# A change to a kernel

A Trainium2 kernel in raw Bass. Each change is traced through the code before it is run; then its result is given, and at the end why.

## The inputs

From the reference program:

~~~python
kernel_name = 'mk_gnn_resnorm_d2_gnn_r8_1fa59f'
~~~

The reference program's inputs, by name, type and shape:

~~~text
x: float32 [6250, 128]
src: int32 [100000]
dst: int32 [100000]
edge_attr_128: float32 [100000, 128]
edge_weight: float32 [100000]
L0_gnn_W1: float32 [128, 128]
L0_gnn_b1: float32 [128]
L0_gnn_W2: float32 [128, 128]
L0_gnn_b2: float32 [128]
L1_gnn_fc_w: float32 [128, 128]
L1_gnn_fc_r_w: float32 [128, 128]
L1_gnn_attn_w: float32 [1, 384]
L1_gnn_loop_w: float32 [128, 128]
~~~

## The kernel

This version passes the check below. Parts that the changes do not touch are left out, as marked.

~~~python
import concourse.bass as bass
from concourse import mybir
from contextlib import ExitStack
FP32 = mybir.dt.float32
BF16 = mybir.dt.bfloat16
I32 = mybir.dt.int32
ALU = mybir.AluOpType
ACT = mybir.ActivationFunctionType
AX = mybir.AxisListType
N, E, D = 6250, 100000, 128
P = 128
W = 128
GT = 8
GE = GT * P
G = -(-E // GE)
# ... lines 16 to 37 stand in the diff
        def sb(name, shape, dt=FP32):
            return ctx.enter_context(nc.sbuf_tensor(name, shape, dt))
        def sem(name):
# ... lines 41 to 47 stand in the diff
        rank_d = scratch("rank_d", (TP * P,), BF16)
        basef_d = scratch("basef_d", (EB * 16,))
        basei_d = scratch("basei_d", (EB * 16,), I32)
        s1_d = scratch("s1_d", (3, NB * P), BF16)
        e_d = scratch("e_d", (TP * P,))
        al_d = scratch("al_d", (E,))
        iota_i = sb("iota_i", [P, P], I32)
        pidx_i = sb("pidx_i", [P, 1], I32)
        iota = sb("iota", [P, P])
        iota_h = sb("iota_h", [P, P], BF16)
        pidx = sb("pidx", [P, 1])
# ... lines 59 to 62 left out
        acc = sb("acc", [P, 2, NA])
        rows = acc[:, 1, 0:NB * D].rearrange("p (b d) -> p b d", d=D)
        erow = acc[:, 1, 0:7 * TP].rearrange("p (a b t) -> p a b t", a=7, t=P)
        srcR, dstR, loI = (erow[:, k].bitcast(I32) for k in range(3))
        ewR, rowF = erow[:, 3], erow[:, 4:7]
        s1P = acc[:, 1, 0:NA // 2].bitcast(BF16)
        loH = sb("loH", [P, EB, P], BF16)
        lin = acc[0:LP, 0, 0:6 * LW].rearrange("p (k j) -> p k j", k=6)
# ... lines 71 to 98 stand in the diff
        xsb = sb("xsb", [P, NB, D])
        x2T = sb("x2T", [P, NA])
        deg3 = x2T[0:3, :]
        dinv = sb("dinv", [P, NB])
        dtmp = sb("dtmp", [P, 2, NB])
        rh = sb("rh", [P, 2, GT, D])
# ... lines 105 to 107 left out
        loB, rankB = (rhH[:, k * 2 * GE:(k + 1) * 2 * GE].rearrange("p (a n) -> p a n", a=2) for k in range(2))
        S1 = S[:, :, :, :].rearrange("p a t w -> p (a t w)")
        ohL, ohR = (S1.bitcast(BF16)[:, k * 2 * GE:(k + 1) * 2 * GE].rearrange("p (a n) -> p a n", a=2) for k in range(2))
# ... lines 111 to 123 left out
        mv = sb("mv", [P, NC, 2])
        sd = sb("sd", [P, NC])
# ... lines 126 to 132 stand in the diff
        ps = [ctx.enter_context(nc.psum_tensor(f"ps{k}", [P, 512], FP32)) for k in range(8)]
        sems = {}
        def s(name):
# ... lines 136 to 145 stand in the diff
            return ap[first * P:(first + n) * P].rearrange("(t p) -> t p", p=P)
# ... lines 147 to 159 stand in the diff
                sp.dma_start(tile[p0:p1, j0:j1], dst[e0:e0 + n].rearrange("(p j) -> p j", p=p1 - p0)
                             ).then_inc(s("lin_loaded"), 16)
            for b in range(0, NB - 1, 8):
                sp.dma_start(xsb[:, b:b + 8, :], x[b * P:(b + 8) * P, :].rearrange("(b p) d -> p b d", p=P)
                             ).then_inc(s("x_loaded"), 16)
            sp.dma_start(xsb[0:NLAST, NB - 1, :], x[(NB - 1) * P:N, :]).then_inc(s("x_loaded"), 16)
            for dram, tile in ((W1, w1), (W2, w2), (fc_w, fcw), (fc_r_w, fcrw), (loop_w, lw)):
                sp.dma_start(tile[:, :], dram[:, :]).then_inc(s("weights_loaded"), 16)
# ... lines 168 to 171 left out
            sp.wait_ge(s("base_made"), 2)
            sp.dma_start(basef_d.rearrange("(a g) -> a g", g=16), base7[:, :]).then_inc(s("base_stored"), 16)
            sp.dma_start(basei_d.rearrange("(a g) -> a g", g=16), base7i[:, :]).then_inc(s("base_stored"), 16)
# ... lines 175 to 178 left out
            sp.wait_ge(s("lo_made"), 1)
            sp.dma_start(lo_d.rearrange("(b t p) -> t b p", t=P, p=P), loH[:, :, :]).then_inc(s("lo_stored"), 16)
            sp.wait_ge(s("rank_rows"), 2)
            sp.dma_start(rank_d.rearrange("(b t p) -> t b p", t=P, p=P), loH[:, :, :]).then_inc(s("lo_stored"), 16)
            def store_chunks(table, made, stored, rows=rows):
                with sp.Fori(0, NCH) as c:
# ... lines 185 to 239 stand in the diff
                             xsb[:, bass.ds(c * NC, NC), :]).then_inc(s("out_stored"), 16)
            sp.wait_ge(s("out_made"), NCH + 1)
            sp.dma_start(out[(NCH - 1) * NC * P:(NB - 1) * P, :].rearrange("(b p) d -> p b d", p=P),
                         xsb[:, (NCH - 1) * NC:NB - 1, :]).then_inc(s("out_stored"), 16)
            sp.dma_start(out[(NB - 1) * P:N, :], xsb[0:NLAST, NB - 1, :]).then_inc(s("out_stored"), 16)
# ... lines 245 to 253 stand in the diff
            nc.gpsimd.iota(iota_i[:, :], [[1, P]], base=0, channel_multiplier=0).then_inc(s("iota_made"), 1)
            nc.gpsimd.iota(pidx_i[:, :], [[1, 1]], base=0, channel_multiplier=1).then_inc(s("iota_made"), 1)
            nc.gpsimd.memset(acc[:, 0, NB * P:NA], 0.0).then_inc(s("tails_set"), 1)
            nc.gpsimd.memset(x2T[:, :], 0.0).then_inc(s("tails_set"), 1)
# ... lines 258 to 280 stand in the diff
            pe.wait_ge(s("ident_made"), 1)
            def rows_to_cols(tile, ready, count):
                nonlocal nbatch
                pe.wait_ge(ready, count)
                for h in range(2):
                    if nbatch >= 2:
                        pe.wait_ge(s("cols_copied"), nbatch - 1)
                    n = min(4, EB - 4 * h)
                    for b in range(n):
# ... lines 290 to 301 stand in the diff
            nc.tensor.matmul(ps[3][:, 2 * P:3 * P], fcw[:, :], lw[:, :], start=True, stop=True)
            nc.tensor.transpose(ps[3][:, 3 * P:3 * P + 3], aw3[:, :], ident[0:3, 0:3]).then_inc(s("wprod"), 1)
# ... lines 304 to 307 left out
            for h in range(2):
                pe.wait_ge(s("cols_copied"), nbatch - 1)
# ... lines 310 to 322 left out
            pe.wait_ge(s("deg_state"), G + 1)
# ... lines 324 to 327 left out
            for c in range(NCH):
                pe.wait_ge(s("x1_made"), c + 1)
                for b in range(NC):
                    if b % 4 == 0:
                        pe.wait_ge(s("x1_evac"), c * 2 + (b // 4 + 1))
                    last = nc.tensor.transpose(ps[b // 4][:, (b % 4) * P:(b % 4 + 1) * P],
# ... lines 334 to 351 stand in the diff
            def layer(weight, ready, count, made, evac, turned, psA, rows=rows):
# ... lines 353 to 368 left out
            layer(w2, s("acc_added"), 2 * G + 2, s("x2_made"), s("x2_evac"), s("x2_turned"), (s("l2_free"), s("l2_prod")), xsb)
            pe.wait_ge(s("x2_evac"), 2 * NCH + 2)
# ... lines 371 to 377 stand in the diff
            pe.wait_ge(s("s1_loaded"), 16)
            with pe.Fori(0, G // 2) as i:
                for j in range(2):
                    b = pe.value_load(base_row[0:1, bass.ds(i * 2 + j, 1)], min_val=0, max_val=N - 1)
# ... lines 382 to 400 stand in the diff
                for b in range(n):
                    last = nc.tensor.transpose(ps[h][:, b * P:(b + 1) * P], eC[:, (4 * h + b) * P:(4 * h + b + 1) * P], ident[:, :])
                last.then_inc(s("e_turned"), 1)
            for n in range(4):
                pe.wait_ge(s("ends_made"), n + 1)
                nc.tensor.transpose(ps[6][0:1, 0:LP], lend[0:LP, 0:1], ident[0:LP, 0:LP])
                nc.tensor.transpose(ps[6][0:1, P:P + LP], lend[0:LP, 1:2], ident[0:LP, 0:LP]).then_inc(s("ends_turned"), 1)
                pe.wait_ge(s("carry_made"), n + 1)
                off = 2 if n % 2 else 0
                nc.tensor.transpose(ps[7][0:LP, 0:1], lcar[0:1, off:off + LP], ident[0:1, 0:1]).then_inc(s("carry_turned"), 1)
            pe.wait_ge(s("alpha_loaded"), 16 * (EB + 1))
# ... lines 412 to 417 left out
            pe.wait_ge(s("acc_added"), 3 * G + 3)
# ... lines 419 to 427 left out
        def _(act):
            act.wait_ge(s("deg_clamped"), 1)
            nc.scalar.activation(dtmp[:, 0, :], dtmp[:, 0, :], ACT.Sqrt).then_inc(s("deg_root"), 1)
            def evacuate(turned, count, evac, dest, col0, ready=None):
                with act.Fori(0, NCH) as c:
                    for h in range(2):
                        n = 4 if h == 0 else NC - 4
                        act.wait_ge(turned, c * 2 + (h + 1 + count))
                        act.sem_inc(s("act_passed"))
# ... lines 437 to 442 stand in the diff
                    act.wait_ge(s("l2_free"), c * NC + (b + 4))
# ... lines 444 to 446 left out
                for h in range(2):
                    n = 4 if h == 0 else NC - 4
                    act.wait_ge(s("x2_turned"), c * 2 + (h + 1))
# ... lines 450 to 457 stand in the diff
        @block.vector
        def _(dve):
            v = nc.vector
            steps = [0]
            def link(ins):
                steps[0] += 1
                ins.then_inc(s("dve_step"), 1)
                dve.wait_ge(s("dve_step"), steps[0])
            dve.wait_ge(s("iota_made"), 2)
            link(v.tensor_copy(pidx[:, :], pidx_i[:, :]))
            v.tensor_copy(iota_h[:, :], iota_i[:, :])
# ... lines 469 to 487 stand in the diff
                    n = min(4, EB - 4 * h) * P
                    ncol[0] += 1
# ... lines 490 to 501 stand in the diff
            link(v.tensor_copy(ewP[:, :, 1], split_tmp))
            link(v.tensor_tensor(split_tmp, split_tmp, ewP[:, :, 1], ALU.subtract))
# ... lines 504 to 519 left out
            v.tensor_copy(a2B[:, :], awT[:, 2:3].broadcast_to([P, P])).then_inc(s("awT_copied"), 1)
# ... lines 521 to 523 left out
            dve.wait_ge(s("lo_stored"), 16)
            for h in range(2):
                ncol[0] += 1
                n = min(4, EB - 4 * h)
                dve.wait_ge(s("cols_ready"), ncol[0])
# ... lines 529 to 532 left out
            def deg_onehot(q, slot):
                v.tensor_copy(ewS[:, slot, :, :], ewP[:, ecols(q), :])
                for k in range(GT):
# ... lines 536 to 542 stand in the diff
                    deg_onehot(i * 2 + (j + 1), (j + 1) % 2)
                    b = dve.value_load(base_row[0:1, bass.ds(i * 2 + j, 1)], min_val=0, max_val=N - 1)
# ... lines 545 to 547 left out
                    ins = v.tensor_tensor(win, ps[5 + j][0:3, 0:W], win, ALU.add)
# ... lines 549 to 551 left out
            v.tensor_scalar(dtmp[:, 0, :], dinv[:, :], 1e-30, None, ALU.max).then_inc(s("deg_clamped"), 1)
# ... lines 553 to 557 left out
            dve.sem_inc(s("x1_evac"), 2)
            with dve.Fori(0, NCH) as c:
                for b in range(NC):
# ... lines 561 to 566 stand in the diff
                    last = v.tensor_scalar(S[:, slot, k, :], iota[:, :], rankC[:, col], wcols[:, col], ALU.is_equal, ALU.mult)
                last.then_inc(s("S_built"), 1)
            def edge_pass(p, wcols, extra=None):
# ... lines 570 to 594 stand in the diff
                    dve.wait_ge(s("l1_prod"), c * NC + (b + 1))
                    v.scalar_tensor_tensor(u[:, b, :], ps[4 + b % 4][:, 0:D], dinv[:, col], b1B[:, :], ALU.mult, ALU.add
                                           ).then_inc(s("l1_free"), 1)
                for b in range(NC):
                    dve.wait_ge(s("l1_free"), c * NC + (b + 4))
# ... lines 600 to 606 stand in the diff
                                                  accum_out=t2C[:, bass.ds(q * GT + k, 1)])
                last.then_inc(s("rh_dotted"), 1)
            dve.wait_ge(s("h1_evac"), 2 * NCH + 2)
            dve.sem_inc(s("acc_added"), 1)
            edge_pass(1, ewC, dots)
            dve.wait_ge(s("acc_added"), 2 * G + 2)
            dve.sem_inc(s("l2_free"), 3)
            dve.sem_inc(s("x2_evac"), 2)
            dve.wait_ge(s("h1_stored"), 16 * NCH)
            with dve.Fori(0, NCH) as c:
                for b in range(NC):
                    col = bass.ds(c * NC + b, 1)
# ... lines 619 to 621 left out
                for b in range(NC):
                    dve.wait_ge(s("l2_sigm"), c * NC + (b + 1))
                    v.tensor_tensor(u[:, b, :], u[:, b, :], xsb[:, c * NC + b, :], ALU.add).then_inc(s("l2_res"), 1)
# ... lines 625 to 628 left out
                dve.sem_inc(s("dve_passed"))
# ... lines 630 to 634 left out
                dve.wait_ge(s("l2_rs"), c + 1)
# ... lines 636 to 647 stand in the diff
            link(v.tensor_copy(s1f[:, 0:NB], score[:, :, 1]))
            split3(s1p, s1f[:, 0:NB], dtmp[:, 0, :])
            split3(tab, tabf[:, :], dtmp[:, 1, :])
            dve.wait_ge(s("s1_turned"), 1)
            v.tensor_copy(s1rows[:, :, :], ps[1][0:NB, 0:3 * 64].bitcast(BF16).rearrange("a (k p) -> a k p", k=3)
                          ).then_inc(s("s1_rows"), 1)
# ... lines 654 to 680 stand in the diff
            for h in range(2):
                n = min(4, EB - 4 * h)
                dve.wait_ge(s("e_turned"), h + 1)
                v.tensor_copy(rowF[:, 0, 4 * h:4 * h + n, :], ps[h][:, 0:n * P].rearrange("p (b t) -> p b t", t=P)).then_inc(s("e_rows"), 1)
            nscan = [0]
            def run_scan(out_, data, pen, op0, op1, neutral, reverse):
# ... lines 687 to 693 left out
                v.tensor_copy(lend[0:LP, 0:1], out_[:, end:end + 1]).then_inc(s("ends_made"), 1)
# ... lines 695 to 704 left out
            dve.wait_ge(s("e_loaded"), 16)
            run_scan(mL, eL, penL[:, :], ALU.add, ALU.max, -BIG, False)
            run_scan(tL, mL, penN[:, :], ALU.add, ALU.max, -BIG, True)
            v.tensor_tensor(eL, eL, tL, ALU.subtract).then_inc(s("e_shifted"), 1)
# ... lines 709 to 713 left out
            v.tensor_tensor(mL, eL, tL, ALU.mult).then_inc(s("alpha_made"), 1)
# ... lines 715 to 718 left out
            v.memset(acc[:, :, :], 0.0).then_inc(s("acc_added"), 1)
            edge_pass(2, eC)
            dve.wait_ge(s("acc_added"), 3 * G + 3)
            dve.sem_inc(s("fin_free"), 3)
            dve.sem_inc(s("out_made"), 1)
            with dve.Fori(0, NCH) as c:
# ... lines 725 to 733 left out
                dve.sem_inc(s("dve_passed"))
# ... lines 735 to 763 left out
~~~

## The check

Each version is built for the chip and then run in the instruction-level simulator with its race detector on. The run must end, and the outputs must be finite and agree with the reference within bounds. A version can fail by a data race, a semaphore race, a deadlock, NaN or inf, wrong values, a read of memory that it has not written, or a refusal by the build. The simulator fills memory that was never written with NaN and refuses most reads of bytes that still belong to an earlier tile.

## Change 1, to the kernel above

~~~diff
--- before.py
+++ after.py
@@ -16,22 +16,32 @@
 T = G * GT
 EB = -(-T // P)
 TP = EB * P
-RG = 14
-IT = G // RG
+HG = G // 2
+UG = 14
+IT = G // UG
+RG = 7
+RTN = G // RG
 RT = RG * GT
+BACK = (0, 1, 2, 0, 1, 2, 3)
+NBACK = max(BACK) + 1
+RHS = (0, 1, 2, 3, 4) * 2 + (0, 1, 2, 3)
+NRH = max(RHS) + 1
+RS = RG + NBACK + NRH - 2
+CREDIT = 16
 NB = -(-N // P)
 NC = 7
 NCH = NB // NC
 NLAST = N - (NB - 1) * P
 NA = NB * P + W
 FT = E // P
+REST = FT - (EB - 1) * P
 FR = E - FT * P
 LP, LW = 125, 800
 FAR = float(1 << 20)
 BIG = 1.0e30
 EPS = 1.0e-5
 SLOPE = 0.01
-assert G * GE == T * P and IT * RG == G and NCH * NC == NB and LP * LW == E
+assert G * GE == T * P and IT * UG == G and 2 * RG == UG and HG == RG * IT and TP - T >= RT and NCH * NC == NB and LP * LW == E
 def build(nc, x, src, dst, edge_attr, edge_weight, W1, b1, W2, b2, fc_w, fc_r_w, attn_w, loop_w, out):
     ctx = ExitStack()
     with ctx:
@@ -41,7 +51,7 @@
             return ctx.enter_context(nc.semaphore(name))
         def scratch(name, shape, dt=FP32):
             return nc.dram_tensor(name, shape, dt).ap()
-        x1_d = scratch("x1_d", (NB * P, D))
+        parked_d = scratch("parked_d", (HG, P, GT * D))
         h1_d = scratch("h1_d", (NB * P, D))
         x2_d = scratch("x2_d", (NB * P, D))
         lo_d = scratch("lo_d", (TP * P,), BF16)
@@ -71,28 +81,27 @@
         dL, dprevL, dnextL = (lin[:, k].bitcast(I32) for k in range(3))
         eL, mL, tL = (lin[:, k] for k in range(3))
         tabf, s1f = acc[:, 0, 0:NB], acc[:, 0, 64:64 + G]
-        tab, s1p = (acc[:, 0, 256 + 128 * k:256 + 128 * k + 3 * 32].bitcast(BF16).rearrange("p (k b) -> p k b", k=3)[:, :, 0:NB]
-                    for k in range(2))
+        s1p = acc[:, 0, 256:256 + 3 * 32].bitcast(BF16).rearrange("p (k b) -> p k b", k=3)[:, :, 0:NB]
         s1w = acc[:, 0, 512:512 + 3 * 64].bitcast(BF16).rearrange("p (k b) -> p k b", k=3)[:, :, 0:G]
         s1rows = acc[0:NB, 0, 1024:1024 + 3 * P // 2].bitcast(BF16).rearrange("a (k p) -> a k p", k=3)
-        prod = acc[:, 0, 6 * LW:6 * LW + GT * NB].rearrange("p (t a) -> p t a", a=NB)
-        mask = acc[:, 0, 6 * LW + GT * NB:6 * LW + GT * NB + GT * NB // 2].bitcast(BF16).rearrange("p (t a) -> p t a", a=NB)
+        tab = acc[:, 1, 5400:5400 + 3 * 32].bitcast(BF16).rearrange("p (k b) -> p k b", k=3)[:, :, 0:NB]
+        prod = acc[:, 1, 5500:5500 + GT * NB].rearrange("p (t a) -> p t a", a=NB)
         sameL = sb("sameL", [LP, LW], BF16)
         penL = sb("penL", [LP, LW], BF16)
         penN = sb("penN", [LP, LW], BF16)
         srcC = sb("srcC", [P, TP], I32)
-        hiC = sb("hiC", [P, TP], BF16)
+        hiC = sb("hiC", [P, TP])
         rankC = sb("rankC", [P, TP])
         ewC = sb("ewC", [P, TP])
         t2C = sb("t2C", [P, TP])
-        eC = sb("eC", [P, TP])
+        eC = t2C
         dmin = sb("dmin", [P, EB])
         base7 = sb("base7", [EB, 16])
         base7i = sb("base7i", [EB, 16], I32)
         baseB = sb("baseB", [P, EB * 16])
         base_row = sb("base_row", [1, EB * 16], I32)
-        stage = sb("stage", [P, RT], I32)
-        ring = sb("ring", [P, RT, D])
+        stage = sb("stage", [P, 2, RT], I32)
+        ring = sb("ring", [P, RS, GT, D])
         S = sb("S", [P, 2, GT, W])
         SH = S[:, :, :, :].bitcast(BF16)
         ewS = sb("ewS", [P, 2, GT, 3], BF16)
@@ -126,7 +135,7 @@
         rs = sb("rs", [P, NC])
         epsc = sb("epsc", [P, 1])
         selC = ewC
-        ends = 6 * LW + 2 * GT * NB
+        ends = 6 * LW
         lend, lini = acc[:, 0, ends:ends + 2], acc[:, 0, ends + 2:ends + 3]
         lrow = acc[0:1, 0, ends + 4:ends + 4 + 2 * P].rearrange("a (k p) -> a k p", k=2)
         lcar = acc[0:1, 0, ends + 4 + 2 * P:ends + 6 + 3 * P]
@@ -136,10 +145,24 @@
             if name not in sems:
                 sems[name] = sem(name)
             return sems[name]
+        rhv = [rh[:, 0], rh[:, 1]] + [ring[:, RG + NBACK + k] for k in range(NRH - 2)]
         gathered = [sem(f"gathered{j}") for j in range(RG)]
+        parked = [sem(f"parked{j}") for j in range(RG)]
+        reloaded = [sem(f"reloaded{j}") for j in range(RG)]
         rh_loaded = [sem(f"rh_loaded{j}") for j in range(2)]
+        rh2_loaded = [sem(f"rh2_loaded{j}") for j in range(UG)]
         lo_loaded = [sem(f"lo_loaded{j}") for j in range(2)]
+        rank_loaded = [sem(f"rank_loaded{j}") for j in range(2)]
         block = ctx.enter_context(nc.Block())
+        def summed_by(p, n):
+            return CREDIT + p * G + n
+        def group(p, it, j):
+            if p == 1:
+                return it * UG + j, j % RG
+            pair, fresh = divmod(j, 2)
+            return it * RG + (pair + HG * fresh), pair if fresh else RG + BACK[pair % RG]
+        def last_use(seq, j):
+            return next(d for d in range(1, len(seq) + 1) if seq[(j - d) % len(seq)] == seq[j])
         def ecols(q, n=GT):
             return bass.ds(q * GT, n)
         def erows(ap, first, n):
@@ -147,13 +170,12 @@
         @block.sync
         def _(sp):
             sp.wait_ge(s("pads_set"), 6)
-            for dram, tile in ((dst, dstR), (edge_weight, ewR), (src, srcR)):
+            for dram, tile, loaded in ((src, srcR, s("src_loaded")), (dst, dstR, s("dst_loaded")), (edge_weight, ewR, s("ew_loaded"))):
                 for b in range(EB - 1):
-                    sp.dma_start(tile[:, b, :], erows(dram, b * P, P)).then_inc(s("edges_loaded"), 16)
-                rest = FT - (EB - 1) * P
-                sp.dma_start(tile[0:rest, EB - 1, :], erows(dram, (EB - 1) * P, rest)).then_inc(s("edges_loaded"), 16)
-                sp.dma_start(tile[rest:rest + 1, EB - 1, 0:FR],
-                             dram[FT * P:E].rearrange("(a n) -> a n", a=1)).then_inc(s("edges_loaded"), 16)
+                    sp.dma_start(tile[:, b, :], erows(dram, b * P, P)).then_inc(loaded, 16)
+                sp.dma_start(tile[0:REST, EB - 1, :], erows(dram, (EB - 1) * P, REST)).then_inc(loaded, 16)
+                sp.dma_start(tile[REST:REST + 1, EB - 1, 0:FR],
+                             dram[FT * P:E].rearrange("(a n) -> a n", a=1)).then_inc(loaded, 16)
             for tile, p0, p1, j0, j1, e0 in ((dL, 0, LP, 0, LW, 0), (dprevL, 0, 1, 1, LW, 0), (dprevL, 1, LP, 0, LW, LW - 1),
                                              (dnextL, 0, LP - 1, 0, LW, 1), (dnextL, LP - 1, LP, 0, LW - 1, E - LW + 1)):
                 n = (p1 - p0) * (j1 - j0)
@@ -185,55 +207,62 @@
                     sp.wait_ge(made, c + 1)
                     sp.dma_start(table[bass.ds(c * NC * P, NC * P), :].rearrange("(b p) d -> p b d", p=P),
                                  rows[:, bass.ds(c * NC, NC), :]).then_inc(stored, 16)
-            store_chunks(x1_d, s("x1_made"), s("x1_stored"))
-            def load_rh(q, slot, n=GT):
-                sp.dma_start(rh[:, slot, 0:n, :], edge_attr[bass.ds(q * GE, n * P), :].rearrange("(t p) d -> p t d", p=P)
-                             ).then_inc(rh_loaded[slot], 16)
-            def load_all_rh(used, base, tails):
+            def park(r):
+                with sp.Fori(0, RG) as t:
+                    for j in range(RG):
+                        sp.wait_ge(gathered[j], t * (16 * GT) + 16 * GT * (2 * r * RTN + 1))
+                        sp.dma_start(parked_d[bass.ds(t * RG + j, 1), :, :].rearrange("a p n -> (a p) n"),
+                                     ring[:, j, :, :]).then_inc(parked[j], 16)
+                for j in range(RG):
+                    sp.wait_ge(parked[j], 16 * RG * (r + 1))
+            def reload(p, t, j):
+                sp.wait_ge(s("summed"), t * UG + (summed_by(p, 1) + 2 * (j - last_use(BACK, j))))
+                sp.dma_start(ring[:, RG + BACK[j], :, :], parked_d[bass.ds(t * RG + j, 1), :, :].rearrange("a p n -> (a p) n")
+                             ).then_inc(reloaded[j], 16)
+            park(0)
+            with sp.Fori(0, IT) as t:
+                for j in range(RG):
+                    reload(0, t, j)
+            def rh_rows(q, n=GT):
+                return edge_attr[bass.ds(q * GE, n * P), :].rearrange("(t p) d -> p t d", p=P)
+            def load_last_rh(tile, loaded, tails):
+                sp.dma_start(tile[0:FR, FT - (G - 1) * GT, :], edge_attr[FT * P:E, :]).then_inc(s("tail_loaded"), 16)
+                sp.wait_ge(s("tail_loaded"), 16 * tails)
+                sp.dma_start(tile[:, 0:FT - (G - 1) * GT, :], rh_rows(G - 1, FT - (G - 1) * GT)).then_inc(loaded, 16)
+            store_chunks(h1_d, s("h1_made"), s("h1_stored"))
+            for j in range(2):
+                sp.wait_ge(lo_loaded[j], 16 * (G // 2 + 1))
+            for j in range(2):
+                sp.dma_start(rh[:, j], rh_rows(j)).then_inc(rh_loaded[j], 16)
+            with sp.Fori(1, G // 2 - 1) as i:
                 for j in range(2):
-                    load_rh(j, j)
-                with sp.Fori(1, G // 2 - 1) as i:
-                    for j in range(2):
-                        sp.wait_ge(used, i * 2 + (j - 1 + base))
-                        load_rh(i * 2 + j, j)
-                sp.wait_ge(used, base + G - 3)
-                load_rh(G - 2, 0)
-                sp.wait_ge(used, base + G - 2)
-                sp.dma_start(rh[0:FR, 1, FT - (G - 1) * GT, :], edge_attr[FT * P:E, :]).then_inc(s("tail_loaded"), 16)
-                sp.wait_ge(s("tail_loaded"), 16 * tails)
-                load_rh(G - 1, 1, FT - (G - 1) * GT)
-            store_chunks(h1_d, s("h1_made"), s("h1_stored"))
-            load_all_rh(s("rh_dotted"), 0, 1)
+                    sp.wait_ge(s("rh_dotted"), i * 2 + (j - 1))
+                    sp.dma_start(rh[:, j], rh_rows(i * 2 + j)).then_inc(rh_loaded[j], 16)
+            sp.wait_ge(s("rh_dotted"), G - 3)
+            sp.dma_start(rh[:, 0], rh_rows(G - 2)).then_inc(rh_loaded[0], 16)
+            sp.wait_ge(s("rh_dotted"), G - 2)
+            load_last_rh(rh[:, 1], rh_loaded[1], 1)
             store_chunks(x2_d, s("x2_made"), s("x2_stored"), xsb)
-            sp.wait_ge(s("s1_rows"), 1)
-            sp.dma_start(s1_d[:, :].rearrange("k (a p) -> a k p", p=P), s1rows[:, :, :]).then_inc(s("s1_stored"), 16)
-            sp.wait_ge(s("s1_stored"), 16)
-            sp.wait_ge(s("s1_cleared"), 1)
-            sp.dma_start(s1P[0:3, 0:NB * P], s1_d[:, :]).then_inc(s("s1_loaded"), 16)
-            sp.wait_ge(s("lo_stored"), 32)
-            def load_lo(q, slot):
-                for dram, tile in ((lo_d, loB), (rank_d, rankB)):
-                    sp.dma_start(tile[:, slot, :], dram[bass.ds(q * GE, GE)].rearrange("(a n) -> a n", a=1)
-                                 .broadcast_to([P, GE])).then_inc(lo_loaded[slot], 16)
+            park(1)
+            sp.wait_ge(s("selected"), 2 * G + 1)
             for j in range(2):
-                load_lo(j, j)
-            with sp.Fori(1, G // 2 + 1) as i:
-                for j in range(2):
-                    sp.wait_ge(s("onehot_built"), i * 2 + (j - 1))
-                    load_lo(i * 2 + j, j)
-            sp.wait_ge(s("e_rows"), 2)
-            sp.dma_start(e_d.rearrange("(b t p) -> t b p", t=P, p=P), rowF[:, 0, :, :]).then_inc(s("e_stored"), 16)
-            sp.wait_ge(s("e_stored"), 16)
-            sp.dma_start(eL, e_d[0:E].rearrange("(p j) -> p j", p=LP)).then_inc(s("e_loaded"), 16)
-            sp.wait_ge(s("alpha_made"), 1)
-            sp.dma_start(al_d.rearrange("(p j) -> p j", p=LP), mL).then_inc(s("alpha_stored"), 16)
-            sp.wait_ge(s("alpha_stored"), 16)
-            for b in range(EB - 1):
-                sp.dma_start(rowF[:, 0, b, :], erows(al_d, b * P, P)).then_inc(s("alpha_loaded"), 16)
-            sp.dma_start(rowF[0:rest, 0, EB - 1, :], erows(al_d, (EB - 1) * P, rest)).then_inc(s("alpha_loaded"), 16)
-            sp.dma_start(rowF[rest:rest + 1, 0, EB - 1, 0:FR], al_d[FT * P:E].rearrange("(a n) -> a n", a=1)
-                         ).then_inc(s("alpha_loaded"), 16)
-            load_all_rh(s("summed"), 2 * G, 2)
+                sp.wait_ge(lo_loaded[j], 16 * (G + 2))
+                sp.wait_ge(rank_loaded[j], 16 * (G // 2 + 1))
+            def load_pair(t, j, last=False):
+                reload(2, t, j)
+                for h in range(2):
+                    n = 2 * j + h
+                    q, _ = group(2, t, n)
+                    sp.wait_ge(s("summed"), t * UG + (summed_by(2, 1) + n - last_use(RHS, n)))
+                    if last and h:
+                        load_last_rh(rhv[RHS[n]], rh2_loaded[n], 2)
+                    else:
+                        sp.dma_start(rhv[RHS[n]], rh_rows(q)).then_inc(rh2_loaded[n], 16)
+            with sp.Fori(0, IT - 1) as t:
+                for j in range(RG):
+                    load_pair(t, j)
+            for j in range(RG):
+                load_pair(IT - 1, j, j == RG - 1)
             with sp.Fori(0, NCH - 1) as c:
                 sp.wait_ge(s("out_made"), c + 2)
                 sp.dma_start(out[bass.ds(c * NC * P, NC * P), :].rearrange("(b p) d -> p b d", p=P),
@@ -245,9 +274,9 @@
             sp.wait_ge(s("out_stored"), 16 * (NCH + 1))
         @block.gpsimd
         def _(pool):
+            nc.gpsimd.memset(srcR[:, EB - 1, :], 0).then_inc(s("pads_set"), 1)
             nc.gpsimd.memset(dstR[:, EB - 1, :], int(FAR)).then_inc(s("pads_set"), 1)
             nc.gpsimd.memset(ewR[:, EB - 1, :], 0.0).then_inc(s("pads_set"), 1)
-            nc.gpsimd.memset(srcR[:, EB - 1, :], 0).then_inc(s("pads_set"), 1)
             nc.gpsimd.memset(xsb[:, NB - 1, :], 0.0).then_inc(s("pads_set"), 1)
             nc.gpsimd.memset(dprevL[:, 0:LW], -1).then_inc(s("pads_set"), 1)
             nc.gpsimd.memset(dnextL[:, 0:LW], -1).then_inc(s("pads_set"), 1)
@@ -258,23 +287,44 @@
             nc.gpsimd.memset(ones_h[:, :], 1.0).then_inc(s("tails_set"), 1)
             nc.gpsimd.memset(ones3[:, :], 1.0).then_inc(s("tails_set"), 1)
             nc.gpsimd.memset(epsc[:, :], EPS).then_inc(s("tails_set"), 1)
-            def gather_pass(p, table):
-                with pool.Fori(0, IT) as it:
-                    for j in range(RG):
-                        pool.wait_ge(s("staged"), it * RG + (p * G + j + 1))
+            def turn(p, table, t, half, free):
+                first = p == 0 and isinstance(t, int)
+                pool.wait_ge(s("staged"), t + (p * RTN + 1))
+                for j in range(RG):
+                    free(j)
+                    pool.sem_inc(s("pool_passed"))
+                    for k in range(GT):
+                        c = j * GT + k
+                        pool.indirect_dma_start(
+                            ring[:, j, k, :], None, table[:, :],
+                            bass.IndirectOffsetOnAxis(ap=stage[:, half, c:c + 1], axis=0)).then_inc(gathered[j], 16)
+                    if j == RG // 2:
+                        for m in range(RG):
+                            if not (isinstance(t, int) and t + p == 0):
+                                pool.wait_ge(gathered[m], t * (16 * GT) + 16 * GT * p * RTN)
                         pool.sem_inc(s("pool_passed"))
-                        for k in range(GT):
-                            c = j * GT + k
-                            pool.indirect_dma_start(
-                                ring[:, c, :], None, table[:, :],
-                                bass.IndirectOffsetOnAxis(ap=stage[:, c:c + 1], axis=0)).then_inc(gathered[j], 16)
-            pool.wait_ge(s("x1_stored"), 16 * NCH)
-            gather_pass(0, x1_d)
+                        nc.gpsimd.tensor_copy(stage[:, 1 - half, :], srcC[:, bass.ds(t * RT + RT, RT)]).then_inc(s("staged"), 1)
+            def parked_pass(p, table):
+                r = p // 2
+                turn(p, table, 0, 0, lambda j: None)
+                with pool.Fori(0, RG // 2) as i:
+                    for h in range(2):
+                        turn(p, table, i * 2 + (1 + h), 1 - h, lambda j: pool.wait_ge(parked[j], i * 32 + 16 * (r * RG + 1 + h)))
+                turn(p, table, RG, 1, lambda j: pool.wait_ge(parked[j], 16 * RG * (r + 1)))
+                with pool.Fori(0, RG // 2) as i:
+                    for h in range(2):
+                        turn(p, table, i * 2 + (RG + 1 + h), h,
+                             lambda j: pool.wait_ge(s("summed"), i * (2 * UG) + (summed_by(p, 2 * j + 2) + h * UG)))
+            pool.wait_ge(s("src_cols"), 1)
+            nc.gpsimd.tensor_copy(stage[:, 0, :], srcC[:, 0:RT]).then_inc(s("staged"), 1)
+            parked_pass(0, x)
             pool.wait_ge(s("h1_stored"), 16 * NCH)
-            gather_pass(1, h1_d)
+            with pool.Fori(0, RTN // 2) as i:
+                for h in range(2):
+                    turn(1, h1_d, i * 2 + h, h, lambda j: pool.wait_ge(s("summed"), i * UG + (summed_by(1, j + 1) + (h - 1) * RG)))
             nc.gpsimd.memset(s1P, 0.0).then_inc(s("s1_cleared"), 1)
             pool.wait_ge(s("x2_stored"), 16 * NCH)
-            gather_pass(2, x2_d)
+            parked_pass(2, x2_d)
         @block.tensor
         def _(pe):
             nbatch = 0
@@ -290,12 +340,12 @@
                         last = nc.tensor.transpose(ps[nbatch % 2][:, b * P:(b + 1) * P], tile[:, 4 * h + b, :], ident[:, :])
                     last.then_inc(s("cols_ready"), 1)
                     nbatch += 1
+            rows_to_cols(rowF[:, 1], s("rowF_made"), 1)
+            rows_to_cols(rowF[:, 2], s("rowF_made"), 2)
+            rows_to_cols(rowF[:, 0], s("rowF_made"), 3)
             pe.wait_ge(s("dmin_made"), 1)
             nc.tensor.transpose(ps[2][0:EB, 0:P], dmin[:, :], ident[:, :]).then_inc(s("dmin_turned"), 1)
-            rows_to_cols(rowF[:, 0], s("rowF_made"), 1)
-            rows_to_cols(ewR, s("edges_loaded"), 16 * 3 * (EB + 1))
-            rows_to_cols(rowF[:, 1], s("rowF_made"), 2)
-            rows_to_cols(rowF[:, 2], s("rowF_made"), 3)
+            rows_to_cols(ewR, s("ew_loaded"), 16 * (EB + 1))
             pe.wait_ge(s("weights_loaded"), 16 * 8)
             nc.tensor.transpose(ps[3][:, 0:P], fcw[:, :], ident[:, :])
             nc.tensor.transpose(ps[3][:, P:2 * P], fcrw[:, :], ident[:, :])
@@ -334,18 +384,40 @@
                                                rows[:, c * NC + b, :], ident[:, :])
                     if b in (3, NC - 1):
                         last.then_inc(s("x1_turned"), 1)
+            def lookups(r):
+                with pe.Fori(0, G // 2) as i:
+                    for j in range(2):
+                        pe.wait_ge(s("onehot_built"), i * 2 + (j + 1 + r * (G + 1)))
+                        for k in range(GT):
+                            for part in range(3):
+                                last = nc.tensor.matmul(ps[4 + j][:, 64 * k:64 * k + NB], ohL[:, j, k * P:(k + 1) * P], tab[:, part, :],
+                                                        start=(part == 0), stop=(part == 2))
+                        for k in range(GT if r else 0):
+                            for part in range(3):
+                                last = nc.tensor.matmul(ps[2 + j][:, k:k + 1], ohR[:, j, k * P:(k + 1) * P],
+                                                        s1w[:, part, bass.ds(i * 2 + j, 1)], start=(part == 0), stop=(part == 2))
+                        last.then_inc(s("looked_up"), 1)
+            pe.sem_inc(s("summed"), CREDIT)
+            pe.wait_ge(s("tables_split"), 1)
+            lookups(0)
             def sum_pass(p):
                 with pe.Fori(0, IT) as it:
-                    for j in range(RG):
-                        pe.wait_ge(gathered[j], it * (16 * GT) + 16 * GT * (p * IT + 1))
-                        pe.wait_ge(s("S_built"), it * RG + (p * (G + 1) + j + 1))
+                    for j in range(UG):
+                        _, slot = group(p, 0, j)
+                        if p == 1:
+                            pe.wait_ge(gathered[slot], it * (2 * 16 * GT) + 16 * GT * (RTN + 1 + j // RG))
+                        elif j % 2:
+                            pe.wait_ge(gathered[slot], it * (16 * GT) + 16 * GT * (p * RTN + RG + 1))
+                        else:
+                            pe.wait_ge(reloaded[j // 2], it * 16 + 16 * (p // 2 * IT + 1))
+                        pe.wait_ge(s("S_built"), it * UG + (p * (G + 1) + j + 1))
                         for k in range(GT):
-                            last = nc.tensor.matmul(ps[2 + j % 2][:, 0:W], ring[:, j * GT + k, :], S[:, j % 2, k, :],
+                            last = nc.tensor.matmul(ps[2 + j % 2][:, 0:W], ring[:, slot, k, :], S[:, j % 2, k, :],
                                                     start=(k == 0), stop=(k == GT - 1))
                         if p == 2:
-                            pe.wait_ge(rh_loaded[j % 2], it * (8 * RG) + 16 * (G // 2 + j // 2 + 1))
+                            pe.wait_ge(rh2_loaded[j], it * 16 + 16)
                             for k in range(GT):
-                                last = nc.tensor.matmul(ps[2 + j % 2][:, W:2 * W], rh[:, j % 2, k, :], S[:, j % 2, k, :],
+                                last = nc.tensor.matmul(ps[2 + j % 2][:, W:2 * W], rhv[RHS[j]][:, k, :], S[:, j % 2, k, :],
                                                         start=(k == 0), stop=(k == GT - 1))
                         last.then_inc(s("summed"), 1)
             sum_pass(0)
@@ -371,7 +443,7 @@
             for b in range(NB):
                 last = nc.tensor.matmul(ps[6][:, 2 * b:2 * b + 2], x2T[:, b * P:(b + 1) * P], v01[:, :], start=True, stop=True)
             last.then_inc(s("scores"), 1)
-            pe.wait_ge(s("tables_split"), 1)
+            pe.wait_ge(s("tables_split"), 2)
             for part in range(3):
                 last = nc.tensor.transpose(ps[1][0:NB, part * 64:(part + 1) * 64].bitcast(BF16), s1p[:, part, :], ident_h[:, :])
             last.then_inc(s("s1_turned"), 1)
@@ -382,19 +454,8 @@
                     last = nc.tensor.matmul(ps[7][:, bass.ds(i * 2 + j, 1)], s1P[:, bass.ds(b, W)], ones_h[:, :],
                                             start=True, stop=True)
                 last.then_inc(s("windows"), 1)
-            pe.wait_ge(s("tables_split"), 3)
-            with pe.Fori(0, G // 2) as i:
-                for j in range(2):
-                    pe.wait_ge(s("onehot_built"), i * 2 + (j + 1))
-                    for k in range(GT):
-                        for part in range(3):
-                            nc.tensor.matmul(ps[4 + j][:, 64 * k:64 * k + NB], ohL[:, j, k * P:(k + 1) * P], tab[:, part, :],
-                                             start=(part == 0), stop=(part == 2))
-                    for k in range(GT):
-                        for part in range(3):
-                            last = nc.tensor.matmul(ps[2 + j][:, k:k + 1], ohR[:, j, k * P:(k + 1) * P],
-                                                    s1w[:, part, bass.ds(i * 2 + j, 1)], start=(part == 0), stop=(part == 2))
-                    last.then_inc(s("looked_up"), 1)
+            pe.wait_ge(s("tables_split"), 4)
+            lookups(1)
             pe.wait_ge(s("e_cols"), 1)
             for h in range(2):
                 n = min(4, EB - 4 * h)
@@ -437,6 +498,19 @@
                         nc.scalar.copy(dest[:, bass.ds(c * (NC * P) + h * 4 * P, n * P)], ps[h][:, 0:n * P]
                                        ).then_inc(evac, 1)
             evacuate(s("x1_turned"), 0, s("x1_evac"), acc[:, 0, :], 0)
+            def load_lo(r):
+                def one(q, j):
+                    for dram, tile, loaded in ((lo_d, loB, lo_loaded[j]), (rank_d, rankB, rank_loaded[j]))[:1 + r]:
+                        act.dma_start(tile[:, j, :], dram[bass.ds(q * GE, GE)].rearrange("(a n) -> a n", a=1)
+                                      .broadcast_to([P, GE])).then_inc(loaded, 16)
+                for j in range(2):
+                    one(j, j)
+                with act.Fori(1, G // 2 + 1) as i:
+                    for j in range(2):
+                        act.wait_ge(s("onehot_built"), i * 2 + (j - 1 + r * (G + 1)))
+                        one(i * 2 + j, j)
+            act.wait_ge(s("lo_stored"), 32)
+            load_lo(0)
             evacuate(s("h1_turned"), 0, s("h1_evac"), acc[:, 0, :], 0)
             with act.Fori(0, NCH) as c:
                 for b in range(NC):
@@ -450,8 +524,26 @@
                     act.sem_inc(s("act_passed"))
                     nc.scalar.copy(x2T[:, bass.ds(c * (NC * P) + h * 4 * P, n * P)], ps[h][:, 0:n * P]
                                    ).then_inc(s("x2_evac"), 1)
+            act.wait_ge(s("s1_rows"), 1)
+            act.dma_start(s1_d[:, :].rearrange("k (a p) -> a k p", p=P), s1rows[:, :, :]).then_inc(s("s1_stored"), 16)
+            act.wait_ge(s("s1_stored"), 16)
+            act.wait_ge(s("s1_cleared"), 1)
+            act.dma_start(s1P[0:3, 0:NB * P], s1_d[:, :]).then_inc(s("s1_loaded"), 16)
+            load_lo(1)
+            act.wait_ge(s("e_rows"), 2)
+            act.dma_start(e_d.rearrange("(b t p) -> t b p", t=P, p=P), rowF[:, 0, :, :]).then_inc(s("e_stored"), 16)
+            act.wait_ge(s("e_stored"), 16)
+            act.dma_start(eL, e_d[0:E].rearrange("(p j) -> p j", p=LP)).then_inc(s("e_loaded"), 16)
             act.wait_ge(s("e_shifted"), 1)
             nc.scalar.activation(eL, eL, ACT.Exp).then_inc(s("e_exp"), 1)
+            act.wait_ge(s("alpha_made"), 1)
+            act.dma_start(al_d.rearrange("(p j) -> p j", p=LP), mL).then_inc(s("alpha_stored"), 16)
+            act.wait_ge(s("alpha_stored"), 16)
+            for b in range(EB - 1):
+                act.dma_start(rowF[:, 0, b, :], erows(al_d, b * P, P)).then_inc(s("alpha_loaded"), 16)
+            act.dma_start(rowF[0:REST, 0, EB - 1, :], erows(al_d, (EB - 1) * P, REST)).then_inc(s("alpha_loaded"), 16)
+            act.dma_start(rowF[REST:REST + 1, 0, EB - 1, 0:FR], al_d[FT * P:E].rearrange("(a n) -> a n", a=1)
+                         ).then_inc(s("alpha_loaded"), 16)
             with act.Fori(0, NCH) as c:
                 act.wait_ge(s("fin_stats"), c + 1)
                 nc.scalar.activation(sd[:, :], mv[:, :, 1], ACT.Sqrt, bias=epsc[:, 0:1]).then_inc(s("fin_root"), 1)
@@ -469,19 +561,9 @@
             link(v.tensor_copy(iota[:, :], iota_i[:, :]))
             v.tensor_scalar(ident_h[:, :], iota[:, :], pidx[:, 0:1], None, ALU.is_equal)
             v.tensor_scalar(ident[:, :], iota[:, :], pidx[:, 0:1], None, ALU.is_equal).then_inc(s("ident_made"), 1)
-            dve.wait_ge(s("edges_loaded"), 16 * 3 * (EB + 1))
-            v.tensor_copy(rowF[:, 0], dstR).then_inc(s("rowF_made"), 1)
-            dve.wait_ge(s("rowF_made"), 1)
-            v.tensor_reduce(dmin[:, :], rowF[:, 0], AX.X, ALU.min).then_inc(s("dmin_made"), 1)
+            dve.wait_ge(s("src_loaded"), 16 * (EB + 1))
             v.tensor_copy(rowF[:, 1], srcR).then_inc(s("rowF_made"), 1)
-            link(v.tensor_scalar(loI, srcR, P - 1, None, ALU.bitwise_and))
-            v.tensor_copy(loH[:, :, :], loI).then_inc(s("lo_made"), 1)
-            dve.wait_ge(s("lo_made"), 1)
-            link(v.tensor_scalar(loI, srcR, 7, None, ALU.arith_shift_right))
-            v.tensor_copy(rowF[:, 2], loI).then_inc(s("rowF_made"), 1)
-            dve.wait_ge(s("dmin_turned"), 1)
-            link(v.tensor_reduce(base7[:, :], ps[2][0:EB, 0:P].rearrange("a (g t) -> a g t", t=GT), AX.X, ALU.min))
-            v.tensor_copy(base7i[:, :], base7[:, :]).then_inc(s("base_made"), 2)
+            v.tensor_scalar(loI, srcR, P - 1, None, ALU.bitwise_and).then_inc(s("lo_split"), 1)
             ncol = [0]
             def cols_from(dest):
                 for h in range(2):
@@ -490,12 +572,25 @@
                     dve.wait_ge(s("cols_ready"), ncol[0])
                     last = v.tensor_copy(dest[:, 4 * P * h:4 * P * h + n], ps[(ncol[0] - 1) % 2][:, 0:n])
                     last.then_inc(s("cols_copied"), 1)
+            cols_from(srcC)
+            dve.wait_ge(s("cols_copied"), ncol[0])
+            v.tensor_copy(srcC[:, T:T + RT], srcC[:, 0:RT]).then_inc(s("src_cols"), 1)
+            dve.wait_ge(s("lo_split"), 1)
+            v.tensor_copy(loH[:, :, :], loI).then_inc(s("lo_made"), 1)
+            dve.wait_ge(s("lo_made"), 1)
+            link(v.tensor_scalar(loI, srcR, 7, None, ALU.arith_shift_right))
+            v.tensor_copy(rowF[:, 2], loI).then_inc(s("rowF_made"), 1)
+            dve.wait_ge(s("dst_loaded"), 16 * (EB + 1))
+            v.tensor_copy(rowF[:, 0], dstR).then_inc(s("rowF_made"), 1)
+            dve.wait_ge(s("rowF_made"), 3)
+            v.tensor_reduce(dmin[:, :], rowF[:, 0], AX.X, ALU.min).then_inc(s("dmin_made"), 1)
+            cols_from(hiC)
             cols_from(rankC)
+            dve.wait_ge(s("dmin_turned"), 1)
+            link(v.tensor_reduce(base7[:, :], ps[2][0:EB, 0:P].rearrange("a (g t) -> a g t", t=GT), AX.X, ALU.min))
+            v.tensor_copy(base7i[:, :], base7[:, :]).then_inc(s("base_made"), 2)
             cols_from(ewC)
-            cols_from(srcC)
-            cols_from(hiC)
             dve.wait_ge(s("cols_copied"), ncol[0])
-            v.tensor_copy(srcC[:, T:T + RT], srcC[:, 0:RT]).then_inc(s("wrapped"), 1)
             split_tmp = t2C[:, :]
             link(v.tensor_copy(ewP[:, :, 0], ewC[:, :]))
             link(v.tensor_tensor(split_tmp, ewC[:, :], ewP[:, :, 0], ALU.subtract))
@@ -536,7 +631,6 @@
                     last = v.tensor_scalar(SH[:, slot, k, 0:W], iota_h[:, :], rankC[:, bass.ds(q * GT + k, 1)], None, ALU.is_equal)
                 last.then_inc(s("deg_onehot"), 1)
             deg_onehot(0, 0)
-            v.tensor_copy(stage[:, :], srcC[:, 0:RT]).then_inc(s("staged"), RG)
             dve.sem_inc(s("deg_state"), 1)
             with dve.Fori(0, G // 2) as i:
                 for j in range(2):
@@ -561,6 +655,40 @@
                     last = v.tensor_scalar(rows[:, c * NC + b, :], xsb[:, c * NC + b, :],
                                            dinv[:, bass.ds(c * NC + b, 1)], None, ALU.mult)
                 last.then_inc(s("x1_made"), 1)
+            def split3(parts, full, tmp):
+                link(v.tensor_copy(parts[:, 0, :], full))
+                link(v.tensor_tensor(tmp, full, parts[:, 0, :], ALU.subtract))
+                link(v.tensor_copy(parts[:, 1, :], tmp))
+                link(v.tensor_tensor(tmp, tmp, parts[:, 1, :], ALU.subtract))
+                v.tensor_copy(parts[:, 2, :], tmp).then_inc(s("tables_split"), 1)
+            def onehots(r, q, i, j):
+                dve.wait_ge(lo_loaded[j], i * 16 + 16 * (r * (G // 2 + 1) + 1))
+                last = v.tensor_scalar(ohL[:, j, :], loB[:, j, :], pidx[:, 0:1], None, ALU.is_equal)
+                if r:
+                    dve.wait_ge(rank_loaded[j], i * 16 + 16)
+                    last = v.tensor_scalar(ohR[:, j, :], rankB[:, j, :], pidx[:, 0:1], None, ALU.is_equal)
+                last.then_inc(s("onehot_built"), 1)
+            def lookups(r, dest):
+                onehots(r, 0, 0, 0)
+                with dve.Fori(0, G // 2) as i:
+                    for j in range(2):
+                        q = i * 2 + j
+                        onehots(r, q + 1, i + j, (j + 1) % 2)
+                        dve.wait_ge(s("looked_up"), i * 2 + (j + 1 + r * G))
+                        if r:
+                            v.tensor_tensor(eC[:, ecols(q)], ps[2 + j][:, 0:GT], t2C[:, ecols(q)], ALU.add)
+                        dve.wait_ge(s("selected"), i * 2 + (j + 1 + r * G))
+                        for k in range(GT):
+                            col = bass.ds(q * GT + k, 1)
+                            last = v.scalar_tensor_tensor(prod[:, k, :], iota[:, 0:NB], hiC[:, col], ps[4 + j][:, 64 * k:64 * k + NB],
+                                                          ALU.is_equal, ALU.mult, accum_out=dest[:, col])
+                        last.then_inc(s("selected"), 1)
+            dve.wait_ge(s("x1_evac"), 2 * NCH + 2)
+            split3(tab, dinv[:, :], dtmp[:, 1, :])
+            dve.sem_inc(s("selected"), 1)
+            lookups(0, t2C)
+            dve.wait_ge(s("selected"), G + 1)
+            link(v.tensor_tensor(t2C[:, 0:T], t2C[:, 0:T], ewC[:, 0:T], ALU.mult))
             def build_S(q, slot, wcols):
                 for k in range(GT):
                     col = bass.ds(q * GT + k, 1)
@@ -570,25 +698,22 @@
                 naccs = 2 if p == 2 else 1
                 build_S(0, 0, wcols)
                 with dve.Fori(0, IT) as it:
-                    for j in range(RG):
-                        q = it * RG + j
-                        build_S(q + 1, (j + 1) % 2, wcols)
+                    for j in range(UG):
+                        q, _ = group(p, it, j)
+                        build_S(group(p, it, j + 1)[0], (j + 1) % 2, wcols)
                         if extra:
                             extra(q, it, j)
                         b = dve.value_load(base_row[0:1, bass.ds(q, 1)], min_val=0, max_val=N - 1)
                         win = acc[:, 0:naccs, bass.ds(b, W)]
-                        dve.wait_ge(s("acc_added"), it * RG + (p * (G + 1) + j + 1))
-                        dve.wait_ge(s("summed"), it * RG + (p * G + j + 1))
+                        dve.wait_ge(s("acc_added"), it * UG + (p * (G + 1) + j + 1))
+                        dve.wait_ge(s("summed"), it * UG + summed_by(p, j + 1))
                         v.tensor_tensor(win, ps[2 + j % 2][:, 0:naccs * W].rearrange("p (a w) -> p a w", a=naccs), win, ALU.add
                                         ).then_inc(s("acc_added"), 1)
-                        v.tensor_copy(stage[:, j * GT:(j + 1) * GT], srcC[:, ecols(q + RG)]).then_inc(s("staged"), 1)
-            dve.wait_ge(s("x1_evac"), 2 * NCH + 2)
             dve.sem_inc(s("acc_added"), 1)
-            edge_pass(0, ewC)
+            edge_pass(0, t2C)
             dve.wait_ge(s("acc_added"), G + 1)
             dve.sem_inc(s("l1_free"), 3)
             dve.sem_inc(s("h1_evac"), 2)
-            dve.wait_ge(s("x1_stored"), 16 * NCH)
             with dve.Fori(0, NCH) as c:
                 for b in range(NC):
                     col = bass.ds(c * NC + b, 1)
@@ -600,7 +725,7 @@
                     last = v.tensor_scalar(rows[:, c * NC + b, :], u[:, b, :], 0.0, dinv[:, bass.ds(c * NC + b, 1)], ALU.max, ALU.mult)
                 last.then_inc(s("h1_made"), 1)
             def dots(q, it, j):
-                dve.wait_ge(rh_loaded[j % 2], it * (16 * RG // 2) + (16 * (j // 2 + 1)))
+                dve.wait_ge(rh_loaded[j % 2], it * (16 * UG // 2) + (16 * (j // 2 + 1)))
                 dve.sem_inc(s("dve_passed"))
                 for k in range(GT):
                     last = v.scalar_tensor_tensor(rh[:, j % 2, k, :], rh[:, j % 2, k, :], 1.0, v2B[:, :], ALU.mult, ALU.mult,
@@ -636,12 +761,6 @@
                 for b in range(NC):
                     last = v.tensor_scalar(xsb[:, c * NC + b, :], u[:, b, :], mv[:, b, 0:1], rs[:, b:b + 1], ALU.subtract, ALU.mult)
                 last.then_inc(s("x2_made"), 1)
-            def split3(parts, full, tmp):
-                link(v.tensor_copy(parts[:, 0, :], full))
-                link(v.tensor_tensor(tmp, full, parts[:, 0, :], ALU.subtract))
-                link(v.tensor_copy(parts[:, 1, :], tmp))
-                link(v.tensor_tensor(tmp, tmp, parts[:, 1, :], ALU.subtract))
-                v.tensor_copy(parts[:, 2, :], tmp).then_inc(s("tables_split"), 1)
             dve.wait_ge(s("scores"), 1)
             score = ps[6][:, 0:2 * NB].rearrange("p (b k) -> p b k", k=2)
             v.tensor_copy(tabf[:, :], score[:, :, 0])
@@ -654,27 +773,8 @@
             dve.wait_ge(s("windows"), G // 2)
             link(v.tensor_copy(s1f[:, :], ps[7][:, 0:G]))
             split3(s1w, s1f[:, :], selC[:, 0:G])
-            def onehots(q, i, j):
-                dve.wait_ge(lo_loaded[j], i * 32 + 32)
-                v.tensor_scalar(ohL[:, j, :], loB[:, j, :], pidx[:, 0:1], None, ALU.is_equal)
-                v.tensor_scalar(ohR[:, j, :], rankB[:, j, :], pidx[:, 0:1], None, ALU.is_equal).then_inc(s("onehot_built"), 1)
-            onehots(0, 0, 0)
-            with dve.Fori(0, G // 2) as i:
-                for j in range(2):
-                    q = i * 2 + j
-                    onehots(q + 1, i + j, (j + 1) % 2)
-                    v.tensor_tensor(mask[:, :, :], iota[:, 0:NB].unsqueeze(1).broadcast_to([P, GT, NB]),
-                                    hiC[:, ecols(q)].unsqueeze(2).broadcast_to([P, GT, NB]), ALU.is_equal).then_inc(s("sel_step"), 1)
-                    dve.wait_ge(s("looked_up"), i * 2 + (j + 1))
-                    dve.wait_ge(s("sel_step"), i * 4 + (2 * j + 1))
-                    v.tensor_tensor(prod[:, :, :], ps[4 + j][:, :].rearrange("p (k c) -> p k c", c=64)[:, :, 0:NB], mask[:, :, :], ALU.mult
-                                    ).then_inc(s("sel_step"), 1)
-                    v.tensor_tensor(eC[:, ecols(q)], ps[2 + j][:, 0:GT], t2C[:, ecols(q)], ALU.add)
-                    dve.wait_ge(s("sel_step"), i * 4 + (2 * j + 2))
-                    dve.sem_inc(s("dve_passed"))
-                    last = v.tensor_reduce(selC[:, ecols(q)], prod[:, :, :], AX.X, ALU.add)
-                last.then_inc(s("selected"), 1)
-            dve.wait_ge(s("selected"), G // 2)
+            lookups(1, selC)
+            dve.wait_ge(s("selected"), 2 * G + 1)
             v.memset(eC[:, T:TP], 0.0)
             link(v.tensor_tensor(eC[:, 0:T], eC[:, 0:T], selC[:, 0:T], ALU.add))
             v.scalar_tensor_tensor(eC[:, 0:T], eC[:, 0:T], SLOPE, eC[:, 0:T], ALU.mult, ALU.max).then_inc(s("e_cols"), 1)
~~~

### Trace

**1. Hunks in order.**
- Constants: UG=14, IT=7, RG=7, RTN=14, RT=56, HG=49, RS=7+4+5-2=14, CREDIT=16. G=98, T=784, TP=896.
- DRAM: `parked_d` (49,128,1024) replaces `x1_d`.
- SBUF: `tab` and `prod` move to acc[:,1]; `hiC` becomes fp32; `eC` is `t2C`; `stage` has two halves; `ring` has 14 slots; `ends`=4800.
- New semaphores `parked`, `reloaded`, `rh2_loaded`, `rank_loaded`; helpers `group`, `summed_by`, `last_use`.
- SP: separate load semaphores, park/reload, rh loads; the lo, s1, e and alpha DMAs move to ACT.
- Pool: stages indices itself, `turn`, `parked_pass`, gathers `x` itself in pass 0.
- PE: new transpose order, `lookups(0)`, `lookups(1)`, a new `sum_pass`.
- DVE: src first; `lookups(0, t2C)` times `ewC`; fused select with `accum_out`; new edge order.

**2. Space and overlaps.** The ring was 112·128·4 = 57344 B and is now 14·8·128·4 = 57344 B. `hiC` adds 1792 B and `eC` drops 3584 B, so use falls. `tab` is 5400:5496 and `prod` 5500:5892 of acc[:,1], below 6400. Could `tab` overwrite live x1 rows? PE reads rows for its transposes, and `dve.wait_ge(s("x1_evac"), 2 * NCH + 2)` = 16 follows all 14 evacuations. In phase 2, s1P covers 0:3200 and rowF[:,0] 3584:4480, both apart from `tab`. lcar ends at 4800+6+384 = 5190.

**3. Early column order.** PE turns rowF[1], rowF[2], rowF[0], ewR; DVE takes srcC, hiC, rankC, ewC. The orders match. PE batch 4 needs `cols_copied`≥3, supplied by `cols_from(hiC)`, before which DVE needs its own `rowF_made`=3, loads and earlier PE batches. DVE waits `dmin_turned` after rankC, and PE issues that transpose after rowF[0]. Batches 6 and 7 need 5 and 6 copies, both made by then. Each input has 6+1+1 = 8 DMAs, 128 = `16 * (EB + 1)`. No cycle. `wrapped` is gone; no printed line waited on it.

**4. lookups(0).** ACT fills lo slots 50 times each. DVE onehot q+1: j=0 uses slot 1, value 16i+16; j=1 uses slot 0, value 16(i+1)+16. Last q+1=98: slot 0, value 800, the 50th load. A load of q waits `onehot_built`≥q-1, so group q-2 is read; q=99 waits 98. The source range ends at 102400 of 114688.
PE group q waits built≥q+1, issued after DVE's select of q-2, so bank 4+j is free: VectorE is strict FIFO. DVE overwrites ohL slot (q+1)%2 after `looked_up`≥q, the count for q-1.

**5. Second round.** `onehot_built` gains 99 per round, matching `r * (G + 1)`; `looked_up` gains 98, matching `r * G`. `selected` starts at 1: group q waits q+1+98r, ending at 99 then 197 = 2G+1. `rank_loaded` is raised only for r=1 (slice `[:1 + r]`) and waits start at 16. `tables_split`: 1 dinv, 2 s1p, 3 tab, 4 s1w; PE waits 1, 2, 4.

**6. Values of pass 0.** ohL selects lo, `tab` holds dinv[b·128+p], and the fused compare picks hi, so t2C is dinv[src]. Multiplied by ewC and applied to gathered x, this equals the old ew·(x·dinv). The `[P,1]` sums are read as scalars after `link`, so VectorE's stale read of a just-written scalar is closed. The final extra `build_S` uses group(0,6,14)=49, a written column.

**7. Stage halves.** Turns 0..13 use halves 0,1,0,…,1: t=0→0, t=1+h→1-h, t=7→1, t=8+h→h. `staged` starts at 1 and gains one per turn, matching `t + (p * RTN + 1)`. The turn-13 copy reads columns 784:840, the wrapped first 56. Could a gather of the previous turn still read the half being overwritten? Every m waits 128·(14p+t). For m≤3 this turn's gathers are already in flight on that semaphore: could they stand in? `free(j)` first waited on parked or summed, whose makers waited on `gathered[j]`, so the old count was complete. Pass 2, turn 0 has an empty `free`, but `x2_stored` follows all of pass 1. Closed.

**8. Parking.** SP stores turn t slot j after gathered[j]≥128(t+1+28r). Pool reuse at t=1+2i+h waits 32i+16(7r+1+h), exactly t stores. Turn 7 waits 112(r+1). Turn 8+2i+h waits 28i+16+98p+2j+2+14h, the sum of fresh group j in it=2i+h. Pass 1 waits 16+98+14i+7(h-1)+j+1; at i=0,h=0,j=6 that is 98 sums of pass 0. `park` ends with all `parked` waits before any reload reads DRAM.

**9. Reload.** last_use(BACK) is 4,4,4,3,3,3,7. t=0 values in pass 0: j=0 gives 17-8=9, j=3 gives 17, meaning unit 0 summed; that slot held pair 0. j=6 gives 15. The PE's credit of 16 admits the free ones. Middle t=3, j=0: 42+9=51, unit 34, pair 3 of t=2, whose BACK is 0. Correct. PE waits reloaded 16(it+1)+112 for pass 2, and gathered 128(it+8+14p) for fresh ones. Every wait asks only for units already supplied, so no deadlock.

**10. rh traffic.** Pass 1 loads rh after `h1_made` and `lo_loaded`=800, past the last loB read. Pass 2 waits `selected`=197, lo 1600, rank 800, then fills five buffers; slots 11–13 are never gathered or reloaded. n=5 has d=5: value 213, unit 0 done. Last: group(2,6,13)=42+6+49=97, loaded by `load_last_rh` into ring slot 12; its pad cells hold earlier finite rows. `tail_loaded` 32 matches.

**11. ACT queue moves.** After x2 evacuation ACT waits `s1_rows`, then `s1_cleared`, which Pool signals after pass 1 without needing ACT. e and alpha loads wait `e_rows`=2 and `alpha_made`. SP in park(1) needs only Pool. No cycle.

**12. Operand legality.** Parking pairs `parked_d[...]` as [128,1024] with `ring[:, j, :, :]` as [128,8,128]; byte counts and order agree. The Trainium skill does not say whether a builder demands equal shapes. Pool's copies touch SBUF only. Hidden lines 59–62, 105–107 and 111–123 could alias the ring; of the printed lines only `rhv` does, in slots 11–13.

**13. Weighing.** No printed count, slot or order breaks. The riskiest new access is the stage-half overwrite under live gathers, closed by the `gathered[m]` waits together with `free(j)`. The shape pairing of step 12 is the remaining doubt. The forecast is a pass.

Verdict before the run: it passes the check (chance of passing: 77 in 100).

### Result

The version passed the check.

## Why change 1 passed

A near version failed with a data race:

~~~text
RaceCondition: Single-core race (core 0)
WRITE(rh) without proper synchronization with prior op WRITE(rh) that updates lo_loaded1 to 800, but this WRITE only waited on lo_loaded1 >= 784. Both are SDMA packets (numbered per (queue, engine) ring, over the whole run, in the order their producers registered them): prior is packets on HWDGE queue of Activation (qActDynamicHW) engines 0,1,2,3,4,5,6,7,8,9,10,11,12,13,14,15 (#99 on engine 0); current is packets on HWDGE queue of SP (qSPDynamicHW) engines 0,1,2,3,4,5,6,7,8,9,10,11,12,13,14,15 (#155 on engine 0): different DMA queues, and nothing but a waited semaphore orders packets across qu [cut]
[cut]
~~~

From that version to this one:

~~~diff
--- before.py
+++ after.py
@@ -232,4 +232,6 @@
             store_chunks(h1_d, s("h1_made"), s("h1_stored"))
             for j in range(2):
+                sp.wait_ge(lo_loaded[j], 16 * (G // 2 + 1))
+            for j in range(2):
                 sp.dma_start(rh[:, j], rh_rows(j)).then_inc(rh_loaded[j], 16)
             with sp.Fori(1, G // 2 - 1) as i:
@@ -244,4 +246,7 @@
             park(1)
             sp.wait_ge(s("selected"), 2 * G + 1)
+            for j in range(2):
+                sp.wait_ge(lo_loaded[j], 16 * (G + 2))
+                sp.wait_ge(rank_loaded[j], 16 * (G // 2 + 1))
             def load_pair(t, j, last=False):
                 reload(2, t, j)
~~~

`load_lo` on ACT issues groups 0 to 99, fifty loads per slot, since its loop is `act.Fori(1, G // 2 + 1)`. DVE builds one-hots only up to group 98, so in slot 1 its last wait, `lo_loaded[j], i * 16 + 16 * (r * (G // 2 + 1) + 1)` at i = 48, asks for 784. Group 99's load takes `lo_loaded1` to 800 and no consumer waits for it. `loB` is a view of `rhH`; that definition is left out, but the message calls both writes `WRITE(rh)`.

SP then writes `rh[:, j]` for pass 1. Everything it waited on proves the reads finished, not that dead prefetch. The near version fails exactly so: prior write on the Activation queue, "updates lo_loaded1 to 800", current write on the SP queue, "only waited on lo_loaded1 >= 784".

The added `sp.wait_ge(lo_loaded[j], 16 * (G // 2 + 1))` is 800 and closes it. The second hunk does the same before pass 2: 1600 for lo, 800 for rank. A run without only that second hunk is not run.

The rule comes from the message ("nothing but a waited semaphore orders packets" across queues) and from the Trainium skill on DMA: only the completion semaphore's full count shows that data landed.

The trace in hindsight. The forecast was right. Steps 4 and 10 hold the deciding facts: step 4 has the q=99 load waiting 98 and DVE ending at group 98; step 10 quotes the 800, 1600 and rank 800 waits. The two were not joined: step 10 justifies the wait as "past the last loB read", which is true, yet the last read of slot 1 needs only 784, and the wait exists for a load nobody reads. Step 13 named the stage halves as riskiest instead. The counts recompute. Step 12's remark on aliasing rested on left-out lines; its doubt about the shape pairing in parking is settled for the build and simulator by the pass. Nothing was run on a chip.

To carry over. When a prefetch loop loads one group beyond what its consumer reads and the buffer is then reused by a DMA on another queue, compare the loader's final semaphore value with the largest value waited on before the reuse, for each slot.
